# A change to a kernel

A Trainium2 kernel in raw Bass. Each change is traced through the code before it is run; then its result is given, and at the end why.

## The inputs

From the reference program:

~~~python
kernel_name = 'mk_flamingo_gated_d1_seqx_r2_f8ad22'
~~~

The reference program's inputs, by name, type and shape:

~~~text
x: float32 [2, 2048, 512]
ctx_1024: float32 [2, 77, 512]
g_xattn: float32 [1]
g_ffn: float32 [1]
L0_xattn_Wq: float32 [512, 512]
L0_xattn_bq: float32 [512]
L0_xattn_Wk: float32 [512, 512]
L0_xattn_bk: float32 [512]
L0_xattn_Wv: float32 [512, 512]
L0_xattn_bv: float32 [512]
L0_ffn_router_gate: float32 [512, 8]
L0_ffn_gate_w: float32 [8, 512, 2048]
L0_ffn_up_w: float32 [8, 512, 2048]
L0_ffn_down_w: float32 [8, 2048, 512]
~~~

## The kernel

This version passes the check below. Parts that the changes do not touch are left out, as marked.

~~~python
import concourse.bass as bass
from concourse import mybir
from contextlib import ExitStack
f32 = mybir.dt.float32
f32r = mybir.dt.float32r
bf16 = mybir.dt.bfloat16
i32 = mybir.dt.int32
ALU = mybir.AluOpType
ACT = mybir.ActivationFunctionType
AX = mybir.AxisListType
P = 128
B, S, H = 2, 2048, 512
T = B * S
KV = 77
E = 8
TOPK = 2
I = 2048
CAP = int(1.25 * ((T * TOPK + E - 1) // E))
HC = H // P
NT = T // P
GT = 4
NG = NT // GT
ST = CAP // P
DROPPED = 1 << 20
EPS = 1e-5
IC = 256
NI = IC // P
NCH = I // IC
BLOCKS = [(0, 512), (512, 512), (1024, 256)]
UNITS = NI * len(BLOCKS)
XPREP = 3
TAIL = 1024
PIECE = 8
NP = NT // PIECE
GATHERS_EARLY = 4
AHEAD = 2
def flamingo_layer(nc, x, ctx_in, g_xattn, g_ffn, Wq, bq, Wk, bk, Wv, bv, router, gate_w, up_w, down_w, out):
    xn2_rows = nc.dram_tensor("xn2_rows", (T, H), f32, kind="Internal").ap()
    x_v = x.rearrange("b (t p) h -> p (b t) h", p=P)
    out_v = out[0:T, :].rearrange("(t p) h -> p t h", p=P)
    xn2_v = xn2_rows.rearrange("(t p) h -> p t h", p=P)
    def row(v):
        return v.rearrange("(a n) -> a n", a=1)
    whole = ExitStack()
    with whole:
        def keeper(ctx):
            def sb(name, shape, dt=f32):
                return ctx.enter_context(nc.sbuf_tensor(name, shape, dt))
            def pb(name, shape, dt=f32):
                return ctx.enter_context(nc.psum_tensor(name, shape, dt))
            def sem(name):
                return ctx.enter_context(nc.semaphore(name))
            return sb, pb, sem
        sb, pb, sem = keeper(whole)
        waited = {name: sem(f"waited_{name}") for name in ("pool", "dve", "pe")}
        def wait_alone(eng, s, value):
            name = {nc.gpsimd.engine: "pool", nc.vector.engine: "dve", nc.tensor.engine: "pe"}[eng.engine]
            eng.wait_ge(s, value)
            eng.sem_inc(waited[name], 1)
        ident = sb("ident", [P, P])
        ffn_tanh = sb("ffn_tanh", [P, 1])
        gather_row = sb("gather_row", [P, (E + AHEAD) * ST], i32)
        scatter_row = sb("scatter_row", [P, (E + AHEAD) * ST], i32)
        slot_gate = sb("slot_gate", [P, (E + AHEAD) * ST])
        n_kept = sb("n_kept", [P, E], i32)
        pos = sb("pos", [P, (E + AHEAD) * NT])
        low = sb("low", [P, (E + AHEAD) * NT])
        gate_head = sb("gate_head", [P, (E + AHEAD) * NT], f32r)
        gate_rest = sb("gate_rest", [P, (E + AHEAD) * NT])
        token = sb("token", [P, NT])
        slot_no = sb("slot_no", [P, P])
        tile_edge = sb("tile_edge", [P, ST + 1])
# ... lines 73 to 81 left out
        MARKS, READS = 7, 6
        def mark_piece(e, c, number, hot, facts, buffers=1):
            dve = nc.vector
            grid = [P, PIECE, ST]
            edges = [P, PIECE, ST + 1]
            at = e * NT + c * PIECE
            if not isinstance(number, int) or number >= buffers:
                dve.wait_ge(tallied, number + (2 - buffers))
            if not isinstance(number, int) or number > 0:
                dve.wait_ge(marked, number * MARKS)
            dve.tensor_tensor(hot[:, :, :], slot_no[:, :].unsqueeze(1).to_broadcast([P, PIECE, P]),
                              low[:, bass.ds(at, PIECE)].unsqueeze(2).to_broadcast([P, PIECE, P]),
                              ALU.is_equal).then_inc(marked, 1)
            dve.tensor_tensor(at_least[:, :, :], pos[:, bass.ds(at, PIECE)].unsqueeze(2).to_broadcast(edges),
                              tile_edge[:, :].unsqueeze(1).to_broadcast(edges), ALU.is_ge).then_inc(marked, 1)
            dve.wait_ge(marked, number * MARKS + 2)
            dve.tensor_tensor(in_tile[:, :, :], at_least[:, :, 0:ST], at_least[:, :, 1:ST + 1], ALU.subtract)\
               .then_inc(marked, 1)
            dve.wait_ge(marked, number * MARKS + 3)
            for n, fact in enumerate((token[:, bass.ds(c * PIECE, PIECE)],
                                      gate_head[:, bass.ds(at, PIECE)].bitcast(f32),
                                      gate_rest[:, bass.ds(at, PIECE)])):
                dve.tensor_tensor(facts[:, :, :, n], in_tile[:, :, :], fact.unsqueeze(2).to_broadcast(grid),
                                  ALU.mult).then_inc(marked, 1)
            dve.tensor_copy(facts[:, :, :, 3], in_tile[:, :, :]).then_inc(marked, 1)
        def tally_marks(bank, c, hot, facts, tallied):
            for t in range(PIECE):
                last = nc.tensor.matmul(bank[:, bass.ds(c * (ST * 4), ST * 4)], hot[:, t, :],
                                        facts[:, t, :, :].rearrange("p a c -> p (a c)"),
                                        start=(t == 0), stop=(t == PIECE - 1))
            last.then_inc(tallied, 1)
        def tally_piece(bank, c, number, hot, facts):
            nc.tensor.wait_ge(marked, number * MARKS + MARKS)
            tally_marks(bank, c, hot, facts, tallied)
        def read_table(bank, e, number):
            dve = nc.vector
            at = bass.ds(e * ST, ST)
            if isinstance(number, int) and number == 0:
                dve.wait_ge(tallied, NP + 1)
            elif isinstance(number, int) and number == 1:
                dve.wait_ge(tallied_1, NP)
            else:
                dve.wait_ge(tallied, number * NP + 1)
            if not isinstance(number, int) or number > 0:
                dve.wait_ge(table_read, number * READS)
            dve.tensor_reduce(fact[:, :, :].rearrange("p a c -> p (a c)"),
                              bank[:, 0:NP * ST * 4].rearrange("p (n f) -> p f n", n=NP), AX.X, ALU.add)\
               .then_inc(table_read, 1)
            dve.wait_ge(table_read, number * READS + 1)
            dve.tensor_copy(gather_row[:, at], fact[:, :, 0]).then_inc(table_read, 1)
            dve.tensor_tensor(spare[:, :], fact[:, :, 3], trash_row[:, :], ALU.mult).then_inc(table_read, 1)
            dve.tensor_tensor(slot_gate[:, at], fact[:, :, 1], fact[:, :, 2], ALU.add).then_inc(table_read, 1)
            dve.wait_ge(table_read, number * READS + 3)
            dve.tensor_tensor(spare[:, :], trash_row[:, :], spare[:, :], ALU.subtract).then_inc(table_read, 1)
            dve.wait_ge(table_read, number * READS + 5)
            dve.tensor_tensor(scatter_row[:, at], fact[:, :, 0], spare[:, :], ALU.add).then_inc(table_read, 1)
        y = sb("y", [P, ST, H])
        first_row_in = [sem(f"first_row_in{t}") for t in range(ST)]
        def gather_first(t):
            nc.gpsimd.indirect_dma_start(y[:, t, :], None, xn2_rows,
                                         bass.IndirectOffsetOnAxis(ap=gather_row[:, t:t + 1], axis=0))\
              .then_inc(first_row_in[t], 16)
        w_raw = [sb(f"w_raw{c}", [P, 1024]) for c in range(3)]
        w_loaded = [sem(f"w_loaded{c}") for c in range(3)]
        def load_part(eng, e, c, part):
            if part < 2:
                src = (gate_w, up_w)[part][bass.ds(e, 1), :, bass.ds(c * IC, IC)].rearrange("a (k p) i -> p (a k) i", p=P)
                dst = w_raw[part][:, :].rearrange("p (k i) -> p k i", k=HC)
            else:
                src = down_w[bass.ds(e, 1), bass.ds(c * IC, IC), :].rearrange("a (k p) h -> p (a k) h", p=P)
                dst = w_raw[part][:, :].rearrange("p (k h) -> p k h", k=NI)
            eng.dma_start(dst, src).then_inc(w_loaded[part], 16)
        routing = whole.enter_context(ExitStack())
        sb, pb, sem = keeper(routing)
        logits = sb("logits", [P, NT, E])
        with ExitStack() as ctx:
            sb, pb, sem = keeper(ctx)
            XS = 4
# ... lines 160 to 165 left out
            def pair(name, shape):
                return [sb(f"{name}_{n}", shape) for n in range(2)]
# ... lines 168 to 173 left out
            half = sb("half", [P, GT])
# ... lines 175 to 185 left out
            KT = sb("KT", [P, HC, B * KV])
# ... lines 187 to 221 left out
            STEPS = NG + 4
            CTX_T, BQ_T, K_T = 0, B, B + 1
            WQ_T = K_T + HC
            BQ_K = WQ_T + HC
            A_ = BQ_K + 1
            V_ = A_ + HC
            ring = [op[0], op[1], sc[0].rearrange("p a n -> p (a n)"), sc[1].rearrange("p a n -> p (a n)")]
            def bank(i, cols, rows=P):
                return ring[i % 4][0:rows, 0:cols]
            def all_of(g):
                return (g + 1) * GT
# ... lines 233 to 273 left out
                def norm(g, mv, mv_done, veps, veps_done, negmean, rstd, rstd_done, shift, shift_done):
                    n = g % 2
                    pool.wait_ge(mv_done, all_of(g))
                    pool.tensor_scalar(veps[n][:, :], mv[n][:, :, 1], EPS, None, ALU.add).then_inc(veps_done, 1)
                    pool.tensor_scalar(negmean[n][:, :], mv[n][:, :, 0], -1.0, None, ALU.mult).then_inc(veps_done, 1)
                    pool.wait_ge(veps_done, 2 * g + 2)
                    pool.tensor_tensor(rstd[n][:, :], veps[n][:, :], half[:, :], ALU.pow).then_inc(rstd_done, 1)
                    pool.wait_ge(rstd_done, g + 1)
                    pool.tensor_tensor(shift[n][:, :], negmean[n][:, :], rstd[n][:, :], ALU.mult).then_inc(shift_done, 1)
# ... lines 283 to 289 left out
                def copy_out(i, dst, src):
                    dve.wait_ge(made, i + 1)
                    nc.vector.tensor_copy(dst, src).then_inc(copied_dve, 1)
                def statistics(g, src, stats, stats_done, mv, mv_done):
                    n = g % 2
                    for j in range(GT):
                        nc.vector.bn_stats(stats[n][:, j, :], src[:, j, :]).then_inc(stats_done, 1)
                    for j in range(GT):
                        dve.wait_ge(stats_done, g * GT + j + 1)
                        nc.vector.bn_aggr(mv[n][:, j, :], stats[n][:, j, :]).then_inc(mv_done, 1)
                def residual(g):
                    n = g % 2
                    dve.wait_ge(exp_done, all_of(g))
                    nc.vector.reciprocal(rsum[n][:, :], esum[n][:, :]).then_inc(rsum_done, 1)
                    dve.wait_ge(rsum_done, g + 1)
                    if g >= 2:
                        dve.wait_ge(x1_stored[n], 16 * (g // 2))
                        dve.wait_ge(xn2_ready, all_of(g - 2))
                    for j in range(GT):
                        dve.wait_ge(attn_done, g * GT + j + 1)
                        nc.vector.scalar_tensor_tensor(x1[n][:, j, :], op[j % 2][:, :], rsum[n][:, j:j + 1],
                                                       xg[g % XS][:, j, :], ALU.mult, ALU.add).then_inc(x1_done, 1)
# ... lines 312 to 361 left out
                def normalise(g, src, shift, shift_done, rstd, dst, ready):
                    act.wait_ge(shift_done, g + 1)
                    for j in range(GT):
                        nc.scalar.activation(dst[:, j, :], src[:, j, :], ACT.Identity, bias=shift[g % 2][:, j:j + 1],
                                             scale=rstd[g % 2][:, j:j + 1]).then_inc(ready, 1)
                def copy_out(i, dst, src):
                    act.wait_ge(made, i + 1)
                    nc.scalar.activation(dst, src, ACT.Copy).then_inc(copied_act, 1)
# ... lines 370 to 421 left out
                def copied(i):
                    pe.wait_ge(copied_dve if i % 2 else copied_act, i // 2 + 1)
                def free(i):
                    if i >= 4:
                        copied(i - 4)
# ... lines 427 to 468 left out
                def transpose(src, j, s):
                    for k in range(HC):
                        last = nc.tensor.transpose(tp[j % 2][:, k, :], src[:, j, k * P:(k + 1) * P], ident[:, :])
                    last.then_inc(s, 1)
                def scores(g, j):
                    batch = g // (NG // B)
                    keys = slice(batch * KV, (batch + 1) * KV)
                    pe.wait_ge(xnT_ready, g * GT + j + 1)
                    for k in range(HC):
                        nc.tensor.matmul(sc[g % 2][:, j, 0:KV], xnT[:, j, k, :], A_s[:, k, keys], start=(k == 0), stop=False)
                    nc.tensor.matmul(sc[g % 2][:, j, 0:KV], ones[0:1, 0:P], bqK[0:1, keys], start=False, stop=True)\
                      .then_inc(scores_done, 1)
                def attend(g, j):
                    pe.wait_ge(exT_ready, g + 1)
                    if g or j >= 2:
                        pe.wait_ge(x1_done, g * GT + j - 1)
                    nc.tensor.matmul(op[j % 2][:, :], exT[:, j, :], V_s[:, g // (NG // B), :], start=True, stop=True)\
                      .then_inc(attn_done, 1)
                def values():
                    pe.wait_ge(v_in, 16)
                    for b in range(B):
                        free(V_ + b)
                        dst = bank(V_ + b, H, KV)
                        for k in range(HC):
                            nc.tensor.matmul(dst, ctxT[:, k, b * KV:(b + 1) * KV], Wv_s[:, k, :],
                                             start=(k == 0), stop=False)
                        nc.tensor.matmul(dst, ones[0:1, 0:KV], bias_s[0:1, 2, :], start=False, stop=True)\
                          .then_inc(made, 1)
# ... lines 497 to 552 left out
        with ExitStack() as ctx:
            sb, pb, sem = keeper(ctx)
            TE = [P, NT, E]
# ... lines 556 to 578 left out
            before = sb("before", [P, P], bf16)
# ... lines 580 to 597 left out
            facts_1 = sb("facts_1", [P, NT, ST, 4], f32r)
            at_least_1 = sb("at_least_1", [P, NT, ST + 1])
            in_tile_1 = sb("in_tile_1", [P, NT, ST])
            one = sb("one", [P, 1])
            apart_done, hot_1_done = sem("apart_done"), sem("hot_1_done")
            at_least_1_done, facts_1_done = sem("at_least_1_done"), sem("facts_1_done")
            marks_ready = sem("marks_ready")
            within = pb("within", [P, 2, E, NT])[:, 0, :, :]
            totals = pb("totals", [P, 2, E, NT])[:, 0, :, :]
            table = [pb(f"table{n}", [P, 512]) for n in range(2)]
            consts = sem("consts")
            exp_in, exp_out = sem("exp_in"), sem("exp_out")
            step = sem("step")
# ... lines 611 to 615 left out
            N_CONSTS = 15
            BITS = 30
            @block.gpsimd
            def _(pool):
# ... lines 620 to 624 left out
                pool.iota(order[:, :], [[-1, E]], base=E, channel_multiplier=0,
                          allow_small_or_imprecise_dtypes=True).then_inc(consts, 1)
                pool.iota(token[:, :], [[P, NT]], base=0, channel_multiplier=1,
                          allow_small_or_imprecise_dtypes=True).then_inc(consts, 1)
                pool.iota(slot_no[:, :], [[1, P]], base=0, channel_multiplier=0,
                          allow_small_or_imprecise_dtypes=True).then_inc(consts, 1)
                pool.iota(tile_edge[:, :], [[P, ST + 1]], base=0, channel_multiplier=0,
                          allow_small_or_imprecise_dtypes=True).then_inc(consts, 1)
                pool.iota(trash_row[:, :], [[P, ST]], base=T, channel_multiplier=1,
                          allow_small_or_imprecise_dtypes=True).then_inc(consts, 1)
                pool.memset(one[:, :], 1.0).then_inc(consts, 1)
                for n in range(2):
                    pool.memset(scan[n][:, :, 0:16], 0.0).then_inc(consts, 1)
                past = slice(E * NT, (E + AHEAD) * NT)
                pool.memset(pos[:, past], float(DROPPED)).then_inc(consts, 1)
                pool.memset(low[:, past], 0.0).then_inc(consts, 1)
                pool.memset(gate_head[:, past].bitcast(f32), 0.0).then_inc(consts, 1)
# ... lines 642 to 647 left out
                for n, fact in enumerate((token[:, :], gate_head[:, NT:2 * NT].bitcast(f32), gate_rest[:, NT:2 * NT])):
                    pool.tensor_tensor(facts_1[:, :, :, n], in_tile_1[:, :, :],
                                       fact.unsqueeze(2).to_broadcast([P, NT, ST]), ALU.mult).then_inc(facts_1_done, 1)
                pool.tensor_copy(facts_1[:, :, :, 3], in_tile_1[:, :, :]).then_inc(facts_1_done, 1)
                pool.wait_ge(table_read, READS)
                for t in range(GATHERS_EARLY):
                    gather_first(t)
            @block.scalar
            def _(act):
                act.wait_ge(exp_in, 1)
                nc.scalar.activation(prob[:, :, :], shifted[:, :, :], ACT.Exp).then_inc(exp_out, 1)
                act.wait_ge(marks_ready, 1)
                act.wait_ge(consts, N_CONSTS)
                for c in range(NP):
                    if c >= 2:
                        act.wait_ge(hot_1_done, c - 1)
                    for t in range(PIECE):
                        at = NT + c * PIECE + t
                        nc.scalar.activation(apart[c % 2][:, t, :], slot_no[:, :], ACT.Square, scale=-1.0,
                                             bias=low[:, at:at + 1]).then_inc(apart_done, 1)
                    act.wait_ge(apart_done, (c + 1) * PIECE)
                    nc.scalar.activation(hot_1[:, c * PIECE:(c + 1) * PIECE, :], apart[c % 2][:, :, :], ACT.Relu,
                                         scale=-1.0, bias=one[:, 0:1]).then_inc(hot_1_done, 1)
            @block.vector
            def _(dve):
                chain = [0]
                def then(ins):
                    ins.then_inc(step, 1)
                    chain[0] += 1
                    dve.wait_ge(step, chain[0])
                def over_e(v):
                    return v.unsqueeze(2).to_broadcast(TE)
# ... lines 680 to 686 left out
                def top(values, best, hot_one):
                    then(nc.vector.tensor_reduce(best, values, AX.X, ALU.max))
                    then(nc.vector.tensor_tensor(tie[:, :, :], values, over_e(best), ALU.is_equal))
                    then(nc.vector.tensor_tensor(tie[:, :, :], tie[:, :, :], order[:, :].unsqueeze(1).to_broadcast(TE), ALU.mult))
                    then(nc.vector.tensor_reduce(pick[:, :], tie[:, :, :], AX.X, ALU.max))
                    then(nc.vector.tensor_tensor(hot_one, tie[:, :, :], over_e(pick[:, :]), ALU.is_equal))
# ... lines 693 to 705 left out
                def running(dst, src):
                    then(nc.vector.tensor_copy(scan[0][:, :, 16:], src))
                    for k in range(5):
                        a, b = scan[k % 2], scan[(k + 1) % 2]
                        then(nc.vector.tensor_tensor(b[:, :, 16:], a[:, :, 16:], a[:, :, 16 - (1 << k):16 + NT - (1 << k)], ALU.add))
                    then(nc.vector.tensor_tensor(dst, scan[1][:, :, 16:], src, ALU.subtract))
# ... lines 712 to 720 left out
                with dve.If(is_crowded == 1):
# ... lines 722 to 725 left out
                    with dve.Fori(0, BITS) as r:
# ... lines 727 to 734 left out
                        dve.wait_ge(trial_counted, r + 1)
                        nc.vector.tensor_reduce(reached[:, :], totals[:, :, :], AX.X, ALU.add).then_inc(step, 1)
                        dve.wait_ge(step, at + 3)
                        nc.vector.tensor_scalar(reached[:, :], reached[:, :], float(CAP), None, ALU.is_ge).then_inc(step, 1)
                        dve.wait_ge(step, at + 4)
                        nc.vector.tensor_tensor(found[:, :], reached[:, :], bit[:, :], ALU.mult).then_inc(step, 1)
                        dve.wait_ge(step, at + 5)
                        nc.vector.tensor_tensor(cut[:, :], cut[:, :], found[:, :], ALU.bitwise_or).then_inc(step, 1)
                        nc.vector.tensor_scalar(bit[:, :], bit[:, :], 1, None, ALU.logical_shift_right).then_inc(step, 1)
                        dve.wait_ge(step, at + 7)
                    chain[0] = base + BITS * 7
# ... lines 746 to 770 left out
                def flat(v):
                    return v.rearrange("p e t -> p (e t)")
# ... lines 773 to 786 left out
                edges = [P, NT, ST + 1]
                nc.vector.tensor_tensor(at_least_1[:, :, :], pos[:, NT:2 * NT].unsqueeze(2).to_broadcast(edges),
                                        tile_edge[:, :].unsqueeze(1).to_broadcast(edges), ALU.is_ge)\
                  .then_inc(at_least_1_done, 1)
                for c in range(NP):
                    mark_piece(0, c, c, hot_of[c % 2], facts_of[c % 2], buffers=2)
                read_table(table[0], 0, 0)
                read_table(table[1], 1, 1)
            @block.tensor
            def _(pe):
                pe.wait_ge(consts, N_CONSTS)
                kept_v = kept[:, :, :].rearrange("p e t -> p (e t)")
                def count():
                    nc.tensor.matmul(totals[:, :, :].rearrange("p e t -> p (e t)"), all_ones[:, :], kept_v, start=True, stop=True)
                    return nc.tensor.matmul(within[:, :, :].rearrange("p e t -> p (e t)"), before[:, :], kept_v, start=True, stop=True)
# ... lines 802 to 819 left out
        with ExitStack() as ctx:
# ... lines 821 to 830 left out
            h_hd = sb("h_hd", [P, NI, CAP], f32r)
            h_rs = sb("h_rs", [P, NI, CAP], f32r)
            silu = sb("silu", [P, 512])
            hfull = sb("hfull", [P, 512])
# ... lines 835 to 847 left out
            gate_done, up_done = sem("gate_done"), sem("up_done")
            tail_gate_done, tail_up_done = sem("tail_gate_done"), sem("tail_up_done")
            tail_down_done = [sem(f"tail_down_done{n}") for n in range(ST - TAIL // P)]
            silu_done, hfull_done, h_head_done, h_split = sem("silu_done"), sem("hfull_done"), sem("h_head_done"), sem("h_split")
            down_done, y_added, y_gated, y_scattered = sem("down_done"), sem("y_added"), sem("y_gated"), sem("y_scattered")
            gate_copied, index_copied = sem("gate_copied"), sem("index_copied")
            y_free = sem("y_free")
            block = ctx.enter_context(nc.Block())
            PAIRS = NCH // 2
            XE = PAIRS * XPREP
            first_banks = [px[:, :, :]] + [b[:, :].rearrange("p (k n) -> p k n", k=HC) for b in py]
            def first_tile(k):
                return (k * 5) // 2
            UNIT = [(c0, w, it) for c0, w in BLOCKS for it in range(NI)]
            MAIN = [u for u in UNIT if u[0] < TAIL]
            TAILS = [u for u in UNIT if u[0] >= TAIL]
            NM, NTL = len(MAIN), len(TAILS)
            MT = TAIL // P
            @block.sync
            def _(sp):
                def fetch(e, c, number):
                    for part in range(3):
                        sp.wait_ge(w_split, number * 3 + (part - 2))
                        load_part(sp, e, c, part)
# ... lines 872 to 881 left out
            def _(pool):
                for t in range(GATHERS_EARLY, ST):
                    gather_first(t)
                def gather_pair(e, k, copies, first=False):
                    for j in range(XPREP):
                        if not first:
                            pool.wait_ge(row_transposed, (e - 1) * XE + k * XPREP + (ST + j - XPREP + 1))
                        pool.tensor_copy(gather_now[:, j:j + 1], gather_row[:, bass.ds(e * ST + first_tile(k) + j, 1)])\
                            .then_inc(index_copied, 1)
                        wait_alone(pool, index_copied, copies + (j + 1))
                        pool.indirect_dma_start(xrow[j][:, :], None, xn2_rows,
                                                bass.IndirectOffsetOnAxis(ap=gather_now[:, j:j + 1], axis=0))\
                            .then_inc(row_in[j], 16)
# ... lines 895 to 897 left out
                def gather_rest(e):
                    with pool.Fori(1, PAIRS) as k:
                        gather_pair(e + 1, k, e * (XE + 1) + k * XPREP)
                def scatter(e, copies):
                    pool.tensor_copy(scatter_now[:, :], scatter_row[:, bass.ds(e * ST, ST)]).then_inc(index_copied, 1)
                    pool.wait_ge(index_copied, copies + 1)
                    for t in range(ST):
                        wait_alone(pool, y_gated, e * ST + (t + 1))
                        pool.indirect_dma_start(out, bass.IndirectOffsetOnAxis(ap=scatter_now[:, t:t + 1], axis=0),
                                                y[:, t, :], None, compute_op=ALU.add).then_inc(y_scattered, 16)
                    pool.wait_ge(y_scattered, e * (ST * 16) + ST * 16)
                    pool.sem_inc(y_free, 1)
# ... lines 910 to 917 left out
            def _(act):
                def split_weights(n, c, loaded):
                    act.wait_ge(w_loaded[c], loaded)
                    nc.scalar.activation(heads[c][n][:, :, :].rearrange("p a b -> p (a b)"), w_raw[c][:, :],
                                         ACT.Copy).then_inc(w_head_done, 1)
                def head_of_rows(par, t, number, bank=px[:, :, :]):
                    act.wait_ge(row_transposed, number)
                    nc.scalar.activation(xT_hd[par][:, :, bass.ds(t * P, P)], bank, ACT.Copy)\
                      .then_inc(xT_head_done, 1)
                def silu_and_head(q, gate_ready, number, c0, width, it):
                    b = q % 2
                    act.wait_ge(*gate_ready)
                    nc.scalar.activation(silu[:, 0:width], pg[b][:, 0:width], ACT.Silu).then_inc(silu_done, 1)
                    act.wait_ge(hfull_done, number + 2)
                    nc.scalar.activation(h_hd[:, it, c0:c0 + width], hfull[:, 0:width], ACT.Copy)\
                      .then_inc(h_head_done, 1)
                for c in range(3):
                    split_weights(0, c, 16)
                for t in range(ST):
                    head_of_rows(0, t, t + 1, first_banks[t % 3])
                with act.Fori(0, E // 2) as p:
                    for par in range(2):
                        e = p * 2 + par
                        with act.Fori(0, PAIRS) as k:
                            m = e * PAIRS + k
                            for w in range(2):
                                u0 = m * (2 * UNITS) + w * UNITS
                                for q, (c0, width, it) in enumerate(UNIT):
                                    if q < NM:
                                        ready = (gate_done, m * (2 * NM) + (w * NM + q + 1))
                                    else:
                                        ready = (tail_gate_done, m * (2 * NTL) + (w * NTL + q - NM + 1))
                                    silu_and_head(q, ready, u0 + (q + 1), c0, width, it)
                                    if q < 3:
                                        split_weights(1 - w, q, m * 32 + (32 + 16 * w))
                                    if w == 0 and q < XPREP:
                                        head_of_rows(1 - par, first_tile(k) + q, m * XPREP + (ST + q + 1))
                        nc.scalar.activation(gate_now[:, :], slot_gate[:, bass.ds(e * ST, ST)], ACT.Copy)\
                          .then_inc(gate_copied, 1)
                        act.wait_ge(gate_copied, e + 1)
                        for t in range(ST):
                            act.wait_ge(y_added, e * (NCH * ST) + ((NCH - 1) * ST + t + 2))
                            nc.scalar.activation(y[:, t, :], y[:, t, :], ACT.Copy, scale=gate_now[:, t:t + 1])\
                              .then_inc(y_gated, 1)
            @block.vector
            def _(dve):
                def rest_of_weights(n, c, number):
                    dve.wait_ge(w_head_done, number)
                    nc.vector.tensor_tensor(rests[c][n][:, :, :].rearrange("p a b -> p (a b)"), w_raw[c][:, :],
                                            heads[c][n][:, :, :].rearrange("p a b -> p (a b)").bitcast(f32),
                                            ALU.subtract).then_inc(w_split, 1)
                def rest_of_rows(par, t, number, bank=px[:, :, :]):
                    dve.wait_ge(xT_head_done, number)
                    nc.vector.tensor_tensor(xT_rs[par][:, :, bass.ds(t * P, P)], bank,
                                            xT_hd[par][:, :, bass.ds(t * P, P)].bitcast(f32), ALU.subtract)\
                      .then_inc(xT_split, 1)
                def product(q, up_ready, number, c0, width, it):
                    dve.wait_ge(*up_ready)
                    dve.wait_ge(silu_done, number)
                    dve.wait_ge(h_split, number)
                    nc.vector.tensor_tensor(hfull[:, 0:width], silu[:, 0:width], pu[q % 2][:, 0:width],
                                            ALU.mult).then_inc(hfull_done, 1)
                def rest_of_h(q, up_ready, number, c0, width, it):
                    dve.wait_ge(h_head_done, number)
                    nc.vector.tensor_tensor(h_rs[:, it, c0:c0 + width], hfull[:, 0:width],
                                            h_hd[:, it, c0:c0 + width].bitcast(f32), ALU.subtract)\
                      .then_inc(h_split, 1)
                dve.sem_inc(y_added, 1)
                dve.sem_inc(hfull_done, 2)
                dve.sem_inc(h_split, 1)
                for c in range(3):
                    rest_of_weights(0, c, c + 1)
                for t in range(ST):
                    rest_of_rows(0, t, t + 1, first_banks[t % 3])
                with dve.Fori(0, E // 2) as p:
                    for par in range(2):
                        e = p * 2 + par
                        with dve.Fori(0, PAIRS) as k:
                            m = e * PAIRS + k
                            for w in range(2):
                                u0 = m * (2 * UNITS) + w * UNITS
                                unit = [(q, (up_done, m * (2 * NM) + (w * NM + q + 1)) if q < NM else
                                         (tail_up_done, m * (2 * NTL) + (w * NTL + q - NM + 1)), u0 + (q + 1)) + u
                                        for q, u in enumerate(UNIT)]
                                for q in range(NM):
                                    product(*unit[q])
                                    if q < NM - 1:
                                        rest_of_h(*unit[q])
                                        rest_of_weights(1 - w, q, m * 6 + (3 * w + 4 + q))
                                    if w == 0 and q < XPREP:
# ... lines 1008 to 1010 left out
                                def sums(anew):
                                    for t in range(ST):
                                        if t < MT:
                                            dve.wait_ge(down_done, m * (2 * MT) + (w * MT + t + 1))
                                        else:
                                            dve.wait_ge(tail_down_done[t - MT], m * 2 + (w + 1))
                                        if anew:
                                            nc.vector.tensor_copy(y[:, t, :], py[t % 2][:, :]).then_inc(y_added, 1)
# ... lines 1019 to 1024 left out
                                if w == 0:
                                    dve.nop()
                                    with dve.If(k == 0):
                                        dve.wait_ge(y_free, e + 1)
                                        sums(True)
                                    with dve.Else():
# ... lines 1031 to 1037 left out
            def _(pe):
                def transpose_rows(rows, bank=px[:, :, :]):
                    for k in range(HC):
                        last = nc.tensor.transpose(bank[:, k, :], rows[:, k * P:(k + 1) * P], ident[:, :])
                    last.then_inc(row_transposed, 1)
                def three_passes(dst, pairs):
                    last = None
                    for n, ((lhd, lrs), (rhd, rrs)) in enumerate(pairs):
                        nc.tensor.matmul(dst, lhd, rhd, start=(n == 0), stop=False)
                        nc.tensor.matmul(dst, lhd, rrs, start=False, stop=False)
                        last = nc.tensor.matmul(dst, lrs, rhd, start=False, stop=(n == len(pairs) - 1))
                    return last
                def gate_and_up(q, w, par, u0, c0, width, it, gate_sem, up_sem):
                    pe.wait_ge(hfull_done, u0 + (q + 1))
                    ic = slice(it * P, (it + 1) * P)
                    for (hd, rs), dst, s in (((wg_hd, wg_rs), pg, gate_sem), ((wu_hd, wu_rs), pu, up_sem)):
                        three_passes(dst[q % 2][:, 0:width],
                                     [((hd[w][:, c, ic], rs[w][:, c, ic]),
                                       (xT_hd[par][:, c, c0:c0 + width], xT_rs[par][:, c, c0:c0 + width]))
                                      for c in range(HC)]).then_inc(s, 1)
                def down(t, w, y0, s):
                    pe.wait_ge(y_added, y0 + max(t, 1))
                    sl = slice(t * P, (t + 1) * P)
                    three_passes(py[t % 2][:, :],
                                 [((h_hd[:, it, sl], h_rs[:, it, sl]), (wd_hd[w][:, it, :], wd_rs[w][:, it, :]))
                                  for it in range(NI)]).then_inc(s, 1)
                for t in range(ST):
                    pe.wait_ge(first_row_in[t], 16)
# ... lines 1066 to 1068 left out
                with pe.Fori(0, E // 2) as p:
                    for par in range(2):
# ... lines 1071 to 1073 left out
                        with pe.Fori(0, PAIRS) as k:
                            m = e * PAIRS + k
                            for w in range(2):
                                u0 = m * (2 * UNITS) + w * UNITS
                                y0 = m * (2 * ST) + w * ST
                                pe.wait_ge(w_split, m * 6 + (3 * w + 3))
                                for q, (c0, width, it) in enumerate(MAIN):
                                    gate_and_up(q, w, par, u0, c0, width, it, gate_done, up_done)
                                    if w == 0 and q < XPREP:
                                        j = q
                                        pe.wait_ge(row_in[j], m * 16 + 16)
                                        pe.wait_ge(xT_split, m * XPREP + (ST + j))
                                        transpose_rows(xrow[j])
                                    if w == 1 and q == 0:
                                        tally_piece(table_bank, k, e * NP + (k + NP), hot, facts)
                                def tail_units(width):
                                    for n, (c0, _, it) in enumerate(TAILS):
                                        gate_and_up(NM + n, w, par, u0, c0, width, it, tail_gate_done, tail_up_done)
                                pe.nop()
                                with pe.If(filled > TAIL + P):
                                    tail_units(2 * P)
                                with pe.Else():
                                    pe.nop()
                                    with pe.If(filled > TAIL):
                                        tail_units(P)
                                    with pe.Else():
                                        pe.sem_inc(tail_gate_done, NTL)
                                        pe.sem_inc(tail_up_done, NTL)
                                    pe.nop()
                                pe.nop()
                                for t in range(MT):
                                    for n, (c0, _) in enumerate(BLOCKS):
                                        if c0 == t * P:
                                            pe.wait_ge(h_split, u0 + (n + 1) * NI + 1)
                                    down(t, w, y0, down_done)
                                pe.nop()
                                with pe.If(filled > TAIL):
                                    pe.wait_ge(h_split, u0 + UNITS + 1)
                                    down(MT, w, y0, tail_down_done[0])
                                with pe.Else():
                                    pe.sem_inc(tail_down_done[0], 1)
                                pe.nop()
                                with pe.If(filled > TAIL + P):
                                    down(MT + 1, w, y0, tail_down_done[1])
# ... lines 1118 to 1120 left out
_INS = ['x', 'ctx_1024', 'g_xattn', 'g_ffn', 'L0_xattn_Wq', 'L0_xattn_bq', 'L0_xattn_Wk', 'L0_xattn_bk',
        'L0_xattn_Wv', 'L0_xattn_bv', 'L0_ffn_router_gate', 'L0_ffn_gate_w', 'L0_ffn_up_w', 'L0_ffn_down_w']
def kernel(**inputs):
# ... lines 1124 to 1129 left out
    for name in _INS:
        a = _np.ascontiguousarray(inputs[name])
        arrays[f"in_{name}_dram"] = a
        args.append(nc.dram_tensor(f"in_{name}_dram", a.shape, _mybir.dt.from_np(a.dtype), kind="ExternalInput").ap())
    args.append(nc.dram_tensor("out_dram", (T + CAP, H), _mybir.dt.float32, kind="ExternalOutput").ap())
# ... lines 1135 to 1138 left out
~~~

## The check

Each version is built for the chip and then run in the instruction-level simulator with its race detector on. The run must end, and the outputs must be finite and agree with the reference within bounds. A version can fail by a data race, a semaphore race, a deadlock, NaN or inf, wrong values, a read of memory that it has not written, or a refusal by the build. The simulator fills memory that was never written with NaN and refuses most reads of bytes that still belong to an earlier tile.

## Change 1, to the kernel above

~~~diff
--- before.py
+++ after.py
@@ -30,6 +30,8 @@
 UNITS = NI * len(BLOCKS)
 XPREP = 3
 TAIL = 1024
+STEP = 32
+LEAST = 384
 PIECE = 8
 NP = NT // PIECE
 GATHERS_EARLY = 4
@@ -63,6 +65,7 @@
         scatter_row = sb("scatter_row", [P, (E + AHEAD) * ST], i32)
         slot_gate = sb("slot_gate", [P, (E + AHEAD) * ST])
         n_kept = sb("n_kept", [P, E], i32)
+        tail_at = sb("tail_at", [P, E], i32)
         pos = sb("pos", [P, (E + AHEAD) * NT])
         low = sb("low", [P, (E + AHEAD) * NT])
         gate_head = sb("gate_head", [P, (E + AHEAD) * NT], f32r)
@@ -601,6 +604,9 @@
             one = sb("one", [P, 1])
             apart_done, hot_1_done = sem("apart_done"), sem("hot_1_done")
             at_least_1_done, facts_1_done = sem("at_least_1_done"), sem("facts_1_done")
+            rounded_i = sb("rounded_i", [P, E], i32)
+            rounded = sb("rounded", [P, E])
+            has_tail = sb("has_tail", [P, E])
             marks_ready = sem("marks_ready")
             within = pb("within", [P, 2, E, NT])[:, 0, :, :]
             totals = pb("totals", [P, 2, E, NT])[:, 0, :, :]
@@ -790,6 +796,13 @@
                   .then_inc(at_least_1_done, 1)
                 for c in range(NP):
                     mark_piece(0, c, c, hot_of[c % 2], facts_of[c % 2], buffers=2)
+                then(nc.vector.tensor_scalar(rounded_i[:, :], scan[1][:, :, 16 + NT - 1], float(STEP - 1), None, ALU.add))
+                then(nc.vector.tensor_scalar(rounded_i[:, :], rounded_i[:, :], 4096 - STEP, None, ALU.bitwise_and))
+                then(nc.vector.tensor_copy(rounded[:, :], rounded_i[:, :]))
+                then(nc.vector.tensor_scalar(has_tail[:, :], scan[1][:, :, 16 + NT - 1], float(TAIL), None, ALU.is_gt))
+                then(nc.vector.tensor_scalar(rounded[:, :], rounded[:, :], float(CAP), None, ALU.subtract))
+                then(nc.vector.tensor_tensor(rounded[:, :], rounded[:, :], has_tail[:, :], ALU.mult))
+                then(nc.vector.tensor_scalar(tail_at[:, :], rounded[:, :], float(TAIL), None, ALU.add))
                 read_table(table[0], 0, 0)
                 read_table(table[1], 1, 1)
             @block.tensor
@@ -929,7 +942,7 @@
                     act.wait_ge(*gate_ready)
                     nc.scalar.activation(silu[:, 0:width], pg[b][:, 0:width], ACT.Silu).then_inc(silu_done, 1)
                     act.wait_ge(hfull_done, number + 2)
-                    nc.scalar.activation(h_hd[:, it, c0:c0 + width], hfull[:, 0:width], ACT.Copy)\
+                    nc.scalar.activation(h_hd[:, it, bass.ds(c0, width)], hfull[:, 0:width], ACT.Copy)\
                       .then_inc(h_head_done, 1)
                 for c in range(3):
                     split_weights(0, c, 16)
@@ -938,6 +951,7 @@
                 with act.Fori(0, E // 2) as p:
                     for par in range(2):
                         e = p * 2 + par
+                        third = act.value_load(tail_at[0:1, bass.ds(e, 1)], min_val=TAIL + STEP - 2 * P, max_val=TAIL)
                         with act.Fori(0, PAIRS) as k:
                             m = e * PAIRS + k
                             for w in range(2):
@@ -947,7 +961,7 @@
                                         ready = (gate_done, m * (2 * NM) + (w * NM + q + 1))
                                     else:
                                         ready = (tail_gate_done, m * (2 * NTL) + (w * NTL + q - NM + 1))
-                                    silu_and_head(q, ready, u0 + (q + 1), c0, width, it)
+                                    silu_and_head(q, ready, u0 + (q + 1), third if q >= NM else c0, width, it)
                                     if q < 3:
                                         split_weights(1 - w, q, m * 32 + (32 + 16 * w))
                                     if w == 0 and q < XPREP:
@@ -979,8 +993,8 @@
                                             ALU.mult).then_inc(hfull_done, 1)
                 def rest_of_h(q, up_ready, number, c0, width, it):
                     dve.wait_ge(h_head_done, number)
-                    nc.vector.tensor_tensor(h_rs[:, it, c0:c0 + width], hfull[:, 0:width],
-                                            h_hd[:, it, c0:c0 + width].bitcast(f32), ALU.subtract)\
+                    nc.vector.tensor_tensor(h_rs[:, it, bass.ds(c0, width)], hfull[:, 0:width],
+                                            h_hd[:, it, bass.ds(c0, width)].bitcast(f32), ALU.subtract)\
                       .then_inc(h_split, 1)
                 dve.sem_inc(y_added, 1)
                 dve.sem_inc(hfull_done, 2)
@@ -992,13 +1006,15 @@
                 with dve.Fori(0, E // 2) as p:
                     for par in range(2):
                         e = p * 2 + par
+                        third = dve.value_load(tail_at[0:1, bass.ds(e, 1)], min_val=TAIL + STEP - 2 * P, max_val=TAIL)
                         with dve.Fori(0, PAIRS) as k:
                             m = e * PAIRS + k
                             for w in range(2):
                                 u0 = m * (2 * UNITS) + w * UNITS
                                 unit = [(q, (up_done, m * (2 * NM) + (w * NM + q + 1)) if q < NM else
-                                         (tail_up_done, m * (2 * NTL) + (w * NTL + q - NM + 1)), u0 + (q + 1)) + u
-                                        for q, u in enumerate(UNIT)]
+                                         (tail_up_done, m * (2 * NTL) + (w * NTL + q - NM + 1)), u0 + (q + 1),
+                                         third if q >= NM else c0, width, it)
+                                        for q, (c0, width, it) in enumerate(UNIT)]
                                 for q in range(NM):
                                     product(*unit[q])
                                     if q < NM - 1:
@@ -1077,38 +1093,53 @@
                                 u0 = m * (2 * UNITS) + w * UNITS
                                 y0 = m * (2 * ST) + w * ST
                                 pe.wait_ge(w_split, m * 6 + (3 * w + 3))
-                                for q, (c0, width, it) in enumerate(MAIN):
-                                    gate_and_up(q, w, par, u0, c0, width, it, gate_done, up_done)
-                                    if w == 0 and q < XPREP:
-                                        j = q
+                                def next_rows(j):
+                                    if w == 0 and j < XPREP:
                                         pe.wait_ge(row_in[j], m * 16 + 16)
                                         pe.wait_ge(xT_split, m * XPREP + (ST + j))
                                         transpose_rows(xrow[j])
+                                def unit(q, c0, width, tail=False):
+                                    it = UNIT[q][2]
+                                    gate_and_up(q, w, par, u0, c0, width, it, *((tail_gate_done, tail_up_done) if tail
+                                                                               else (gate_done, up_done)))
+                                for q in range(NI):
+                                    unit(q, *BLOCKS[0])
+                                    next_rows(q)
                                     if w == 1 and q == 0:
                                         tally_piece(table_bank, k, e * NP + (k + NP), hot, facts)
-                                def tail_units(width):
-                                    for n, (c0, _, it) in enumerate(TAILS):
-                                        gate_and_up(NM + n, w, par, u0, c0, width, it, tail_gate_done, tail_up_done)
-                                pe.nop()
-                                with pe.If(filled > TAIL + P):
-                                    tail_units(2 * P)
-                                with pe.Else():
-                                    pe.nop()
-                                    with pe.If(filled > TAIL):
-                                        tail_units(P)
-                                    with pe.Else():
+                                def second_and_third(slots):
+                                    start = BLOCKS[1][0]
+                                    third = slots - 2 * P if slots > TAIL else slots
+                                    for q in range(NI, 2 * NI):
+                                        unit(q, start, third - start)
+                                        next_rows(q)
+                                    for q in range(2 * NI, 3 * NI):
+                                        if slots > TAIL:
+                                            unit(q, third, 2 * P, tail=True)
+                                    if slots <= TAIL:
                                         pe.sem_inc(tail_gate_done, NTL)
                                         pe.sem_inc(tail_up_done, NTL)
+                                def by_tokens(choices):
+                                    if len(choices) == 1:
+                                        second_and_third(choices[0])
+                                        return
+                                    half = len(choices) // 2
                                     pe.nop()
-                                pe.nop()
+                                    with pe.If(filled > choices[half - 1]):
+                                        by_tokens(choices[half:])
+                                    with pe.Else():
+                                        by_tokens(choices[:half])
+                                    pe.nop()
+                                by_tokens(list(range(BLOCKS[1][0] + LEAST, CAP + 1, STEP)))
                                 for t in range(MT):
                                     for n, (c0, _) in enumerate(BLOCKS):
                                         if c0 == t * P:
                                             pe.wait_ge(h_split, u0 + (n + 1) * NI + 1)
+                                    if t == MT - 2:
+                                        pe.wait_ge(h_split, u0 + UNITS + 1)
                                     down(t, w, y0, down_done)
                                 pe.nop()
                                 with pe.If(filled > TAIL):
-                                    pe.wait_ge(h_split, u0 + UNITS + 1)
                                     down(MT, w, y0, tail_down_done[0])
                                 with pe.Else():
                                     pe.sem_inc(tail_down_done[0], 1)
~~~

### Trace

1. Hunks in order.
 - Constants `STEP = 32`, `LEAST = 384`.
 - `tail_at`, [P, E] i32, in the whole-kernel scope. `rounded_i`, `rounded`, `has_tail`, [P, E], in the routing scope.
 - Seven chained DVE instructions compute `tail_at` from `scan[1][:, :, 16 + NT - 1]`.
 - ACT and DVE: `h_hd`/`h_rs` slices become `bass.ds(c0, width)`, with the register `third` as start for units q >= NM.
 - PE: units 2 and 3 take a width that depends on `filled`, the tail units a moved start with width 256, and the third transpose goes inside the branches. The full `h_split` wait moves from tile 8 to tile 6.

2. Constants. CAP = int(1.25·1024) = 1280, ST = 10, NI = 2, UNITS = 6, NM = 4, NTL = 2, MT = 8. `choices` is 896, 928, ..., 1280, which is 13 values. Four [P, 8] tensors of 4 bytes add 128 bytes per partition. The total cannot be formed from the printed lines and the growth is small.

3. Do DVE and PE agree on the tail start? For filled = 1030: 1030 + 31 = 1061, and with 4064 gives 1056. Minus 1280 is -224, times 1, plus 1024, is 800. PE takes the least choice not below 1030, 1056, so `third = slots - 2 * P` = 800. For filled = 1280: 1311 & 4064 = 1280, giving 1024 on both sides. For 1024, `has_tail` is 0 and `tail_at` is 1024. The bounds 800 and 1024 hold, and 1024 + 256 = 1280 stays inside CAP.

4. Is the new arithmetic legal and ordered? The AND acts on an i32 tensor with an int immediate, as the shift of `bit` does. The values are small integers, exact in fp32, which the Trainium skill gives as the Vector engine's internal arithmetic. Each instruction goes through `then`, which waits on `step` before the next. `running` ends with k = 4 writing `scan[1]`, so its last column is the inclusive total of the last source. The final call and `n_kept` sit in omitted lines, so equality with `filled` is not shown there.

5. Who writes `tail_at` before the loads? DVE does, in the routing block. ACT and DVE load it in the later block, across the same block boundary that `slot_gate` and `gather_row` cross. The load sits before the k loop and inside par, so it is per expert.

6. Can PE's selection lose increments? For filled ≤ 1024, `unit(2)` and `unit(3)` increment `gate_done` and `up_done`, and `sem_inc` adds NTL to both tail semaphores. Above 1024, units 4 and 5 increment the tail semaphores once each. Per w that is 4 and 2 on either path, matching `w * NM + q + 1` and `w * NTL + q - NM + 1`. `next_rows(2)` runs once per leaf in w == 0; `tally_piece` stays at q == 0, w == 1.

7. PSUM reads beyond the width: ACT reads `pg[0][:, 0:512]` for q = 2 while PE wrote perhaps 0:384. Columns 384:512 hold unit 0's values, since unit 0 wrote all 512 of the same bank (q % 2 = 0), and unit 1 did so for the other bank. They are finite and land in slots at or past `slots`, or are overwritten by the tail. `pe.wait_ge(hfull_done, u0 + (q + 1))`, with the initial 2, protects bank reuse: q = 4 needs u0 + 5, hence product 2 done.

8. Overlapping writes: for slots = 1056, unit 2 writes `h_hd[:, 0, 512:1024]`, then unit 4 writes 800:1056. Is this write after write ordered? Unit 4's head waits for `hfull_done` of product 4. Product 4 waits `h_split` u0 + 5, which with the initial 1 means the rest of unit 3 is done, which waited for `h_head_done` of units 2 and 3. The chain orders the ACT writes and also the DVE writes to `h_rs`.

9. Does a down matmul read a region before the tail rewrites it? The least start is 800, in tile 6 (768:896). Tiles 4 and 5 end at 768 and need only u0 + 5. Tile 6 waits `h_split` u0 + 7, which is all six units. The next pass's h writes follow its `gate_done`, incremented by matmuls behind the down matmuls; the skill has matmuls start and complete in program order. The earlier wait could block only if DVE needed tile 6's down before the tail products and rests were done. Their place is in the omitted part around `sums` and is not shown.

10. Are all columns that down reads written? Previously every pass wrote 1024:1280, since ACT used c0 = 1024 and width 256. Now for filled = 1030 the writes are 0:512, 512:1024 and 800:1056. `down(MT, ...)` reads `h_hd[:, it, 1024:1152]` and the same in `h_rs`, so 1056:1152 is not written in this pass. With filled = 1200, slots is 1216, and tile 9 reads to 1280 with 1216:1280 not written.

11. Is that memory written by an earlier pass? Once any expert has filled ≤ 1024, its tail units write 1024:1280, and later experts find stale finite values. Those slots hold no token: table fact 3 is zero there, so `scatter_row` points at the trash rows and the gate is 0. Each slot is its own stationary column, hence its own output row. Kept rows stay right.

12. That leaves expert 0, the first trip (e = 0, k = 0, w = 0). With expert 0 at most 1024, all is written at once. With slots exactly 1152 or 1280, tile ends coincide with written columns. With other counts above 1024, the first down of tile 8 or 9 reads columns of `h_hd` and `h_rs` that nothing printed has written. No memset of them is printed; the allocation lines around are partly omitted. So the fault depends on expert 0's count, which averages 4096·2/8 = 1024 and is not shown.

13. Register slices: `xT_hd[par][:, :, bass.ds(t * P, P)].bitcast(f32)` with a register t already occurs, so the dynamic `bitcast` form is in use. Widths from 256 to 512 fit one bank, and all starts are multiples of 32 fp32.

14. Weighing. Semaphore counts, tail starts and h ordering close. The riskiest access is the down read past `third + 256`. For an expert 0 within 1024 it closes with `bass.ds(c0, width)` at start 1024 writing to 1280. For an expert 0 above 1024 it would be a read of unwritten bytes, met first in the FFN. The forecast leans slightly to a pass, with that read as the leading alternative.

Verdict before the run: it passes the check (chance of passing: 57 in 100).

### Result

The version read memory that it had not written, or went out of bounds.

~~~text
RuntimeError: Attempt to read data for sbuf tensor h_hd (id: 163) accessed memory that's potentially conflicting with
  - A_s (line 50, 
~~~

## Trying a fix

Step 12 found it: the message, cut after `A_s (line 50,`, refuses a read of `h_hd` bytes still held by `A_s`. The repair here writes columns `TAIL` to `CAP` of both `h_hd` and `h_rs` once, ordered before the first head, rest and `down`.

~~~diff
--- before.py
+++ after.py
@@ -866,4 +866,5 @@
             gate_copied, index_copied = sem("gate_copied"), sem("index_copied")
             y_free = sem("y_free")
+            h_cleared = sem("h_cleared")
             block = ctx.enter_context(nc.Block())
             PAIRS = NCH // 2
@@ -998,4 +999,11 @@
                       .then_inc(h_split, 1)
                 dve.sem_inc(y_added, 1)
+                for dst in (h_hd, h_rs):
+                    for t in range(MT, ST):
+                        nc.vector.tensor_tensor(dst[:, :, t * P:(t + 1) * P],
+                                                slot_no[:, :].unsqueeze(1).to_broadcast([P, NI, P]),
+                                                slot_no[:, :].unsqueeze(1).to_broadcast([P, NI, P]),
+                                                ALU.subtract).then_inc(h_cleared, 1)
+                dve.wait_ge(h_cleared, 2 * (ST - MT))
                 dve.sem_inc(hfull_done, 2)
                 dve.sem_inc(h_split, 1)
~~~

Four subtractions of `slot_no` from itself write zeros through the f32r tensors, and DVE waits for all four before it gives `hfull_done` its first 2. Heads on ACT, rests on DVE and every `down` come after that. No buffer is added, only one semaphore, whose total is not printed. The larger risk is a second fault in the moved `h_split` wait or in the omitted order around `sums`. Chance of passing: 77 in 100.

The patched version passed the check.

The run bears out that columns from `TAIL` on were read before they were written; writing them once cures this. The message names only `h_hd`. That `h_rs` had the same gap follows from the code, since `rest_of_h` writes the columns that the head writes, and the run does not show it separately. Nor does the run show which `down` met the fault, and the patched version was not run on a chip. The fix's "before the first head, rest" is too strong: only tail units write past `TAIL`, so the zeros need only come before the first tail head and rest and the first `down` of tile 8 or 9. The price is that DVE's first `rest_of_weights` and the initial `hfull_done` count wait for four subtractions. The change itself stays whole.

## Why change 1 failed

The rule comes from the message and the check: the simulator refuses most reads of bytes that an earlier tensor held and the new one has not written. Before the change, every tail unit wrote `h_hd[:, it, c0:c0 + width]` with c0 = 1024 and width 256, whatever `filled` was; that protected the down reads. On a chip, not run, a matmul is `lhsT.T @ rhs`, so each stale column reaches only its own output row. An empty slot scatters to a trash row at T or beyond. Token rows are unharmed. A stale value may be NaN, though, and a gate of 0 does not remove NaN, so a trash row may become NaN; whether the trash rows are dropped from the result stands in lines left out.

The trace in hindsight. Steps 10 to 12 reached the cause. Step 14 then leaned to a pass because expert 0's count was not printed, although no printed line initialises the columns and `h_hd` is allocated in a scope opened after the attention block's scope has closed. The count itself cannot be computed from the printed code, so the hazard was certain in form but its trigger was not.

Step 12 is also too narrow in saying "That leaves expert 0". If expert 0 has slots = 1152, its own reads are covered, yet columns 1152 to 1279 stay unwritten, and a later expert with slots from 1184 to 1248 would meet the same refusal unless some expert in between wrote them. The patched version closes that case too, since its subtractions reach `CAP`. Step 11's argument about empty slots is sound for the kept rows, but says nothing to a checker that refuses the read itself.

To carry over. When a fixed-position write becomes one whose end depends on a runtime count, compare that end with every fixed-size tile read, on the first trip and on each later trip for which no earlier trip is sure to have filled the rest. Harmless garbage in unused slots does not satisfy a checker that refuses unwritten bytes.
